# Two-layer graph network with edge gathers, scatter-adds and node normalisation

A Trainium2 kernel in raw Bass, and a series of changes to it. Each change is traced through the code, then its result is given.

The kernel runs two edge phases of `NG` = 28 groups, each of `U` = 7 tiles of 128 edges, and after each of them a node phase of `NB` = 49 blocks. In an edge phase gpsimd gathers node rows by indirect DMA, vector, tensor and scalar form the messages, and gpsimd adds them into DRAM accumulators with accumulating indirect DMAs that trail the gathers by two groups. Rows that repeat within a tile are summed through the `same` matrix, and the first edge phase sends the repeats to spare rows. Many buffers come in pairs chosen by the parity of the group, block or tile, and buffers of later phases reuse the bytes of `phase_1` and `phase_2`. Only counted semaphores order the engines; `count`, `slot_count` and `landed_3` turn a group index into the value to await.

## The inputs

The reference program's inputs, by name, type and shape:

~~~text
x: float32 [100000, 32]
src: int32 [25000]
dst: int32 [25000]
edge_attr_3: float32 [25000, 3]
edge_weight: float32 [25000]
edge_weight1: float32 [25000, 1]
L0_gnn_W1: float32 [96, 32]
L0_gnn_b1: float32 [32]
L0_gnn_W2: float32 [32, 32]
L0_gnn_b2: float32 [32]
L0_gnn_W3: float32 [32, 32]
L0_gnn_b3: float32 [32]
L0_gnn_W4: float32 [32, 32]
L0_gnn_b4: float32 [32]
L1_gnn_w1: float32 [1, 64]
L1_gnn_b1: float32 [64]
L1_gnn_w2: float32 [64, 384]
L1_gnn_b2: float32 [384]
~~~

## The kernel

This version passes the check below.

~~~python
from contextlib import ExitStack
from math import sqrt
import concourse.bass as bass
from concourse import mybir
F32 = mybir.dt.float32
I32 = mybir.dt.int32
ALU = mybir.AluOpType
ACT = mybir.ActivationFunctionType
AX_X = mybir.AxisListType.X
P = 128
N, E, D = 100000, 25000, 32
J = 4
WIN = P * J
NW = -(-N // WIN)
NPAD = NW * WIN
NT = -(-E // P)
U = 7
NG = NT // U
HALF = NT // 2
BW = 4
NB = NW // BW
BC = BW * P
PAD_NODE = N + P
EPS = 1e-5
HID, RC = 64, 384
assert NT == NW and NG * U == NT and NG % 2 == 0 and NB * BW == NW and NB % 2 == 1
assert PAD_NODE + NT * P - E <= NPAD
C_00 = 0.25
C_10 = sqrt(3.0 / 32.0)
C_11_0 = sqrt(1.0 / 32.0)
C_11_1 = sqrt(3.0 / 64.0)
C_11_2 = 0.375
def count(g, per, off=0):
    i, k = g
    return i * (2 * per) + (k * per + off)
def slot_count(g, per):
    i, k = g
    return i * per + (k // 2 + 1) * per
def wait(eng, sem, value):
    if isinstance(value, int) and value <= 0:
        return
    eng.wait_ge(sem, value)
def over_pairs(eng, step, n):
    step((0, 0))
    step((0, 1))
    with eng.Fori(0, n // 2 - 1) as i:
        step((i, 2))
        step((i, 3))
    if n % 2:
        step((n // 2 - 1, 2))
def staged(eng, stages, n):
    lag = len(stages)
    def step(s, ends=False):
        for k in reversed(range(lag)):
            if stages[k] and (not ends or 0 <= s[1] - k < n):
                stages[k]((s[0], s[1] - k))
    peeled = lag + 1 + (lag + 1) % 2
    pairs = (n - peeled) // 2
    for s in range(peeled):
        step((0, s), ends=True)
    with eng.Fori(0, pairs) as i:
        step((i, peeled))
        step((i, peeled + 1))
    for s in range(peeled + 2 * pairs, n + lag - 1):
        step((0, s), ends=True)
def act_copy(act, out, in_):
    return act.activation(out, in_, ACT.Copy)
def wait_here(pool, sem, value, passed):
    if isinstance(value, int):
        return wait(pool, sem, value)
    pool.wait_ge(sem, value)
    pool.sem_inc(passed, 1)
class Chain:
    def __init__(self, eng, sem, per):
        self.eng, self.sem, self.per = eng, sem, per
    def begin(self, g):
        self.g, self.n = g, 0
    def mark(self, instruction):
        instruction.then_inc(self.sem, 1)
        self.n += 1
    def need(self, back=0):
        wait(self.eng, self.sem, count(self.g, self.per, self.n - back))
    def end(self):
        assert self.n == self.per, (self.n, self.per)
def gnn_kernel(nc, x, src, dst, ea, ew, ew1, W1, b1, W2, b2, W3, b3, W4, b4, rw1, rb1, rw2, rb2, out):
    x_w = x.rearrange("(w p j) f -> p w (j f)", p=P, j=J)
    out_w = out.rearrange("(w p j) f -> p w (j f)", p=P, j=J)
    def dram(name):
        return nc.dram_tensor(name, (NPAD, D), F32, kind="Internal").ap()
    def windows(a):
        return a.rearrange("(w p j) f -> p w (j f)", p=P, j=J)
    acc_in, acc_out, xc_d, x1_d = dram("acc_in"), dram("acc_out"), dram("xc_d"), dram("x1_d")
    acc_l1 = [dram("acc_l1a"), dram("acc_l1b")]
    with ExitStack() as ctx:
        def sb(name, shape, dt=F32):
            return ctx.enter_context(nc.sbuf_tensor(name, shape, dt))
        phase_1, phase_2 = ExitStack(), ExitStack()
        def sb1(name, shape, dt=F32):
            return phase_1.enter_context(nc.sbuf_tensor(name, shape, dt))
        def sb2(name, shape, dt=F32):
            return phase_2.enter_context(nc.sbuf_tensor(name, shape, dt))
        def sem(name):
            return ctx.enter_context(nc.semaphore(name))
        def pair(make, name, *a):
            return [make(f"{name}{h}", *a) for h in range(2)]
        res = sb("res", [P, NW, P])
        ident = sb("ident", [P, P])
        lower = sb("lower", [P, P])
        zeros = sb("zeros", [P, 512])
        neg_half = sb("neg_half", [P, BW * J])
        tr_i = sb("tr_i", [P, 1], I32)
        tr_f = sb("tr_f", [P, 1])
        key_f = sb("key_f", [P, 2, NT])
        key_i = sb("key_i", [P, 2, NT + U], I32)
        to_spare = sb("to_spare", [P, 2, NT])
        w1e = sb("w1e", [P, NT])
        dir5 = sb("dir5", [P, NT, 5])
        sdst_all = sb("sdst_all", [P, NT + U], I32)
        w1ab = sb("w1ab", [2 * D, D])
        w1c = sb("w1c", [P, P])
        wl = [sb(f"wl{n}", [P, P]) for n in range(3)]
        centre = sb("centre", [P, P])
        centred = sb("centred", [P, P])
        bias = sb("bias", [P, 4])
        rw1c = sb("rw1c", [HID, 2])
        rw_raw = sb("rw_raw", [HID + 1, RC])
        rw = sb("rw", [HID + 1, 24, 16])
        rw_t = sb("rw_t", [HID + 1, 8, 8])
        rows_d = pair(sb, "rows_d", [P, U, P], I32)
        gidx = pair(sb, "gidx", [P, 2, U], I32)
        sidx = pair(sb, "sidx", [P, 2, U], I32)
        gat = pair(sb, "gat", [P, 2, U, D])
        same = sb("same", [P, 2, U, P])
        idx_rows = sb1("idx_rows", [HALF, 2, 2, P], I32)
        val_rows = sb1("val_rows", [HALF, 6, 2, P])
        ea_rows = sb1("ea_rows", [HALF, 2, P * 3])
        rel = sb1("rel", [P, NT, 3])
        relsq = sb1("relsq", [P, NT, 3])
        rnorm = sb1("rnorm", [P, NT])
        rsum = sb1("rsum", [P, NT])
        rinv = sb1("rinv", [P, NT])
        rows_s = pair(sb1, "rows_s", [P, U, P], I32)
        wmsg = sb1("wmsg", [P, 2, U, D])
        earlier = sb1("earlier", [P, 2, U, P])
        dups = sb1("dups", [P, 2, U])
        spare_step = sb1("spare_step", [P, 2, U])
        row_f = sb1("row_f", [P, 2, U])
        msg_t = sb1("msg_t", [2 * D, U, P])
        pay = pair(sb1, "pay", [P, 2, U, D])
        xw = pair(sb1, "xw", [P, U, P])
        xt = sb1("xt", [P, U, P])
        xmean = sb1("xmean", [P, U * J])
        xcen = pair(sb1, "xcen", [P, U, P])
        phase_1.close()
        ld_a = pair(sb, "ld_a", [P, BC])
        ld_b = pair(sb, "ld_b", [P, BC])
        ld_c = pair(sb, "ld_c", [P, BC])
        pre = pair(sb, "pre", [P, BC])
        yc = pair(sb, "yc", [P, BC])
        ysq = pair(sb, "ysq", [P, BC])
        ssq = sb("ssq", [P, BW * J])
        rstd = sb("rstd", [P, BW * J])
        rz = pair(sb, "rz", [P, BW * J])
        vz = pair(sb, "vz", [P, BW * J])
        dz = pair(sb, "dz", [P, BW * J])
        hid = [pair(sb2, f"hid{n}_", [P, BC]) for n in range(4)]
        phase_2.close()
        arow = pair(sb, "arow", [HID, U * P])
        ht = pair(sb, "ht", [HID + 1, U * P])
        feat5 = sb("feat5", [P, U, 8, 5])
        fd = pair(sb, "fd", [P, U, 2, 8])
        fk = pair(sb, "fk", [P, U, 3, 2, 8])
        dprod = sb("dprod", [P, U, 8, 3])
        kp = sb("kp", [P, 2, U, 8, 3])
        prod_s = pair(sb, "prod_s", [P, 16, 16])
        prod_v = pair(sb, "prod_v", [P, 8, 3, 16])
        red_s = sb("red_s", [P, U, 16])
        red_v = sb("red_v", [P, U, 8, 3])
        rq = sb("rq", [P, U, 8, 3])
        msg1 = pair(sb, "msg1", [P, U, D])
        pay1 = pair(sb, "pay1", [P, U, D])
        psum = [ctx.enter_context(nc.psum_tensor(f"bank{n}", [P, 512], F32)) for n in range(8)]
        def two_banks(n):
            return lambda k: psum[n + k // 4][:, (k % 4) * P:(k % 4 + 1) * P]
        s_const = sem("s_const")
        s_fill = sem("s_fill")
        s_wld = sem("s_wld")
        s_eld = sem("s_eld")
        s_zero = sem("s_zero")
        s_zero1 = sem("s_zero1")
        s_erow = sem("s_erow")
        s_ecol = sem("s_ecol")
        s_prep = sem("s_prep")
        s_passed = sem("s_passed")
        s_sum = sem("s_sum")
        s_norm = sem("s_norm")
        s_ready = sem("s_ready")
        s_wchain = sem("s_wchain")
        s_wprep = sem("s_wprep")
        block = ctx.enter_context(nc.Block())
        a_rows = pair(sem, "a_rows")
        a_xw = pair(sem, "a_xwin")
        a_xst = pair(sem, "a_xst")
        a_idx = sem("a_idx")
        a_gat = pair(sem, "a_gat")
        a_same = sem("a_same")
        a_sidx = sem("a_sidx")
        a_xcen = sem("a_xcen")
        a_wmsg = sem("a_wmsg")
        a_dve = sem("a_dve")
        a_xt_p = sem("a_xt_p")
        a_msg_p = sem("a_msg_p")
        a_xw1_p = sem("a_xw1_p")
        a_pay_p = sem("a_pay_p")
        a_xt = sem("a_xt")
        a_msg = sem("a_msg")
        a_xw1 = sem("a_xw1")
        a_pay = sem("a_pay")
        a_sc = [sem("a_sc_in"), sem("a_sc_out")]
        m_ld = pair(sem, "m_ld")
        m_xc = pair(sem, "m_xc")
        m_sum1 = sem("m_sum1")
        m_pre = sem("m_pre")
        m_mm = [sem(f"m_mm{n}") for n in range(5)]
        m_act = [sem(f"m_act{n}") for n in range(4)]
        m_y = sem("m_y")
        m_sq = sem("m_sq")
        m_ssq = sem("m_ssq")
        m_var = sem("m_var")
        m_rs = sem("m_rs")
        m_x1 = sem("m_x1")
        m_st = sem("m_st")
        c_rows = pair(sem, "c_rows")
        c_arow = pair(sem, "c_arow")
        c_ones = sem("c_ones")
        c_gidx = sem("c_gidx")
        c_sidx = sem("c_sidx")
        c_red = sem("c_red")
        c_gat = pair(sem, "c_gat")
        c_same = sem("c_same")
        c_dve = sem("c_dve")
        c_feat = sem("c_feat")
        c_fk = sem("c_fk")
        c_ht = sem("c_ht")
        c_r = sem("c_r")
        c_use = sem("c_use")
        c_msg = sem("c_msg")
        c_pay_p = sem("c_pay_p")
        c_pay = sem("c_pay")
        c_sc = [sem("c_sc_a"), sem("c_sc_b")]
        z_ld = pair(sem, "z_ld")
        z_n = sem("z_n")
        z_sum = sem("z_sum")
        z_dve = sem("z_dve")
        z_y = sem("z_y")
        z_sq = sem("z_sq")
        z_var = sem("z_var")
        z_root = sem("z_root")
        z_r = sem("z_r")
        z_out = sem("z_out")
        z_st = pair(sem, "z_st")
        def landed_3(g, c, more=0):
            i, k = g
            in_pair = [(h + t) % 2 for h in range(k % 2 + 1) for t in range(U)].count(c)
            return i * (16 * U) + 16 * ((k // 2) * U + in_pair + more)
        N_WLD = 16 * (8 * J + 5)
        @block.sync
        def _(sp):
            half = lambda a: a.rearrange("(c r) q -> r c q", c=2)
            sp.dma_start(idx_rows[:, 0], half(src)).then_inc(s_eld, 16)
            sp.dma_start(idx_rows[:, 1], half(dst)).then_inc(s_eld, 16)
            sp.dma_start(val_rows[:, 2], half(ew1)).then_inc(s_eld, 16)
            sp.dma_start(ea_rows[:, :, :], half(ea)).then_inc(s_eld, 16)
            sp.wait_ge(s_fill, 6)
            def load_1(g):
                h = g[1] % 2
                t0 = count(g, U)
                wait(sp, a_same, count(g, 2, -2))
                for rows, a in ((rows_s[h], src), (rows_d[h], dst)):
                    sp.dma_start(rows[:, :, :], a[bass.ds(t0, U), :].partition_broadcast(P)).then_inc(a_rows[h], 16)
                wait(sp, a_xt_p, count(g, 1, -1))
                wait(sp, a_xcen, count(g, 1, -1))
                sp.dma_start(xw[h][:, :, :], x_w[:, bass.ds(t0, U), :]).then_inc(a_xw[h], 16)
            load_1((0, 0))
            for n, wt in enumerate((W1[2 * D:3 * D, :], W2, W3, W4)):
                for j in range(J):
                    s = slice(D * j, D * j + D)
                    sp.dma_start((w1c, *wl)[n][s, s], wt).then_inc(s_wld, 16)
            for n, b in enumerate((b1, b2, b3, b4)):
                for j in range(J):
                    sp.dma_start(bias[D * j:D * j + D, n:n + 1], b).then_inc(s_wld, 16)
            sp.dma_start(w1ab[:, :], W1[0:2 * D, :]).then_inc(s_wld, 16)
            sp.dma_start(rw1c[:, 0:1], rw1).then_inc(s_wld, 16)
            sp.dma_start(rw1c[:, 1:2], rb1).then_inc(s_wld, 16)
            sp.dma_start(rw_raw[0:HID, :], rw2).then_inc(s_wld, 16)
            sp.dma_start(rw_raw[HID:HID + 1, :], rb2).then_inc(s_wld, 16)
            def store_1(g):
                h = g[1] % 2
                sp.wait_ge(a_xcen, count(g, 1, 1))
                sp.dma_start(windows(xc_d)[:, bass.ds(count(g, U), U), :], xcen[h][:, :, :]).then_inc(a_xst[h], 16)
            def step_1(g):
                load_1((g[0], g[1] + 1))
                store_1(g)
            step_1((0, 0))
            with sp.Fori(0, NG // 2 - 1) as i:
                step_1((i, 1))
                step_1((i, 2))
            store_1((0, NG - 1))
            for h in range(2):
                sp.wait_ge(a_xst[h], 16 * NG // 2)
            for s in a_sc:
                sp.wait_ge(s, 16 * NT)
            def load_2(b):
                h = b[1] % 2
                ws = bass.ds(count(b, BW), BW)
                wait(sp, m_pre, count(b, 1, -1))
                for buf, a in ((ld_a[h], acc_in), (ld_b[h], acc_out)):
                    sp.dma_start(buf[:, :].rearrange("p (w c) -> p w c", w=BW), windows(a)[:, ws, :]).then_inc(m_ld[h], 16)
            def load_xc_2(b):
                h = b[1] % 2
                ws = bass.ds(count(b, BW), BW)
                wait(sp, m_y, count(b, 1, -1))
                sp.dma_start(ld_c[h][:, :].rearrange("p (w c) -> p w c", w=BW), windows(xc_d)[:, ws, :]).then_inc(m_xc[h], 16)
            def store_2(b):
                ws = bass.ds(count(b, BW), BW)
                sp.wait_ge(m_x1, count(b, 1, 1))
                sp.dma_start(windows(x1_d)[:, ws, :], res[:, ws, :]).then_inc(m_st, 16)
            staged(sp, [load_2, None, None, None, None, load_xc_2] + [None] * 4 + [store_2], NB)
            def load_3(g):
                h = g[1] % 2
                t0 = count(g, U)
                wait(sp, c_same, count(g, 1, -1))
                sp.dma_start(rows_d[h][:, :, :], dst[bass.ds(t0, U), :].partition_broadcast(P)).then_inc(c_rows[h], 16)
                wait(sp, c_ht, count(g, 1, -1))
                sp.dma_start(arow[h][:, :].rearrange("p (t q) -> p t q", t=U),
                             ew[bass.ds(t0, U), :].partition_broadcast(HID)).then_inc(c_arow[h], 16)
            over_pairs(sp, load_3, NG)
            for s in c_sc:
                sp.wait_ge(s, 16 * NT // 2)
            def load_4(b):
                h = b[1] % 2
                wait(sp, z_sum, count(b, 1, -1))
                for buf, a in ((ld_a[h], acc_l1[0]), (ld_b[h], acc_l1[1])):
                    sp.dma_start(buf[:, :].rearrange("p (w c) -> p w c", w=BW),
                                 windows(a)[:, bass.ds(count(b, BW), BW), :]).then_inc(z_ld[h], 16)
            def store_4(b):
                h = b[1] % 2
                sp.wait_ge(z_out, count(b, 1, 1))
                sp.dma_start(out_w[:, bass.ds(count(b, BW), BW), :],
                             ysq[h][:, :].rearrange("p (w c) -> p w c", w=BW)).then_inc(z_st[h], 16)
            staged(sp, [load_4, None, None, None, None, store_4], NB)
            sp.wait_ge(z_st[0], 16 * (NB // 2 + 1))
            sp.wait_ge(z_st[1], 16 * (NB // 2))
        @block.gpsimd
        def _(pool):
            pool.memset(ident[:, :], 0.0).then_inc(s_const, 1)
            pool.memset(lower[:, :], 1.0).then_inc(s_const, 1)
            pool.iota(tr_i[:, :], [[0, 1]], base=N, channel_multiplier=1).then_inc(s_const, 1)
            pool.memset(neg_half[:, :], -0.5).then_inc(s_const, 1)
            pool.wait_ge(s_const, 4)
            pool.affine_select(out=ident[:, :], in_=ident[:, :], compare_op=ALU.not_equal, fill=1.0, base=0,
                               pattern=[[-1, P]], channel_multiplier=1).then_inc(s_const, 1)
            pool.affine_select(out=lower[:, :], in_=lower[:, :], compare_op=ALU.is_gt, fill=0.0, base=0,
                               pattern=[[-1, P]], channel_multiplier=1).then_inc(s_const, 1)
            def gather(h, c, k, table, sem_):
                pool.indirect_dma_start(gat[h][:, c, k, :], None, table,
                                        bass.IndirectOffsetOnAxis(ap=gidx[h][:, c, k:k + 1], axis=0)).then_inc(sem_, 16)
            def scatter_1(g, c, k):
                h = g[1] % 2
                wait_here(pool, a_sc[c], count(g, 16 * U, 16 * k), s_passed)
                pool.indirect_dma_start((acc_in, acc_out)[c], bass.IndirectOffsetOnAxis(ap=sidx[h][:, 1 - c, k:k + 1], axis=0),
                                        pay[h][:, c, k, :], None, compute_op=ALU.add).then_inc(a_sc[c], 16)
            def ready_1(g):
                wait_here(pool, a_pay, count(g, 1, 1), s_passed)
                wait_here(pool, a_sidx, count(g, 1, 1), s_passed)
            def step_1(g, first=False):
                h = g[1] % 2
                before = (g[0], g[1] - 2)
                wait_here(pool, a_idx, count(g, 1, 1), s_passed)
                wait_here(pool, a_wmsg, count(g, 1, -1), s_passed)
                for k in range(U):
                    gather(h, 0, k, x, a_gat[h])
                    if not first:
                        if k == 0:
                            ready_1(before)
                        scatter_1(before, 0, k)
                    gather(h, 1, k, x, a_gat[h])
                    if not first:
                        scatter_1(before, 1, k)
            step_1((0, 0), first=True)
            step_1((0, 1), first=True)
            pool.wait_ge(s_zero, 32)
            step_1((0, 2))
            step_1((0, 3))
            with pool.Fori(0, NG // 2 - 2) as i:
                step_1((i, 4))
                step_1((i, 5))
            for g in (NG - 2, NG - 1):
                ready_1((0, g))
                for k in range(U):
                    scatter_1((0, g), 0, k)
                    scatter_1((0, g), 1, k)
            for s in a_sc:
                pool.wait_ge(s, 16 * NT)
            pool.wait_ge(a_xw1, 2 * NG)
            def step_2(b):
                h = b[1] % 2
                pool.wait_ge(m_ld[h], slot_count(b, 32))
                wait(pool, m_mm[0], count(b, 1, -1))
                pool.tensor_tensor(ld_a[h][:, :], ld_a[h][:, :], ld_b[h][:, :], ALU.add).then_inc(m_sum1, 1)
                pool.wait_ge(m_sum1, count(b, 1, 1))
                pool.tensor_tensor(pre[h][:, :].rearrange("p (w c) -> p w c", w=BW), ld_a[h][:, :].rearrange("p (w c) -> p w c", w=BW),
                                   res[:, bass.ds(count(b, BW), BW), :], ALU.add).then_inc(m_pre, 1)
            def root_2(b):
                h = b[1] % 2
                pool.wait_ge(m_var, count(b, 1, 1))
                wait(pool, m_x1, count(b, 1, -1))
                pool.tensor_tensor(rz[h][:, :], vz[h][:, :], neg_half[:, :], ALU.pow).then_inc(m_rs, 1)
            staged(pool, [step_2] + [None] * 7 + [root_2], NB)
            def scatter_3(g, k):
                h = g[1] % 2
                c = (h + k) % 2
                earlier_3 = [(h + a) % 2 for a in range(k)].count(c)
                wait_here(pool, c_sc[c], landed_3((g[0], g[1] - 1), c, earlier_3), s_passed)
                pool.indirect_dma_start(acc_l1[c], bass.IndirectOffsetOnAxis(ap=sidx[h][:, 0, k:k + 1], axis=0),
                                        pay1[h][:, k, :], None, compute_op=ALU.add).then_inc(c_sc[c], 16)
            def step_3(g, first=False):
                h = g[1] % 2
                before = (g[0], g[1] - 2)
                wait_here(pool, c_gidx, count(g, 1, 1), s_passed)
                wait_here(pool, c_fk, count(g, 1, -1), s_passed)
                for k in range(U):
                    gather(h, 0, k, x1_d, c_gat[h])
                    if not first:
                        if k == 0:
                            wait_here(pool, c_pay, count(before, 1, 1), s_passed)
                            wait_here(pool, c_sidx, count(before, 1, 1), s_passed)
                        scatter_3(before, k)
            pool.wait_ge(m_st, 16 * NB)
            pool.wait_ge(s_zero1, 32)
            step_3((0, 0), first=True)
            step_3((0, 1), first=True)
            step_3((0, 2))
            step_3((0, 3))
            with pool.Fori(0, NG // 2 - 2) as i:
                step_3((i, 4))
                step_3((i, 5))
            pool.wait_ge(c_pay, NG)
            pool.wait_ge(c_sidx, NG)
            for g in (NG - 2, NG - 1):
                for k in range(U):
                    scatter_3((0, g), k)
            for s in c_sc:
                pool.wait_ge(s, 16 * NT // 2)
            def add_4(b):
                h = b[1] % 2
                pool.wait_ge(z_ld[h], slot_count(b, 32))
                wait(pool, z_y, count(b, 1, -1))
                pool.tensor_tensor(pre[h][:, :], ld_a[h][:, :], ld_b[h][:, :], ALU.add).then_inc(z_sum, 1)
            def norm_4(b):
                h = b[1] % 2
                pool.wait_ge(z_r, count(b, 1, 1))
                wait(pool, z_st[h], slot_count(b, 16) - 16)
                pool.tensor_tensor(ysq[h][:, :].rearrange("p (n f) -> p n f", f=D), yc[h][:, :].rearrange("p (n f) -> p n f", f=D),
                                   rz[h][:, :].unsqueeze(2).broadcast_to([P, BW * J, D]), ALU.mult).then_inc(z_out, 1)
            staged(pool, [add_4, None, None, norm_4], NB)
        @block.scalar
        def _(act):
            act.wait_ge(s_fill, 1)
            for n, a in enumerate((acc_in, acc_out, *acc_l1)):
                act.dma_start(a.rearrange("(p a c) f -> p a (c f)", p=P, c=16),
                              zeros[:, :].unsqueeze(1).broadcast_to([P, NPAD // P // 16, 512])
                              ).then_inc(s_zero if n < 2 else s_zero1, 16)
            act.wait_ge(s_sum, 1)
            act.activation(rnorm[:, :], rsum[:, :], ACT.Sqrt).then_inc(s_norm, 1)
            act.wait_ge(s_wld, N_WLD)
            def step_1(g):
                h = g[1] % 2
                act.wait_ge(a_xt_p, count(g, 1, 1))
                wait(act, a_xw1_p, count(g, 1))
                act_copy(act, xt[:, 0:4, :], psum[0][:, :]).then_inc(a_xt, 1)
                act_copy(act, xt[:, 4:U, :], psum[1][:, 0:3 * P]).then_inc(a_xt, 1)
                act.wait_ge(a_msg_p, count(g, 1, 1))
                wait(act, a_pay_p, count(g, 1))
                act_copy(act, msg_t[:, 0:4, :], psum[2][0:2 * D, :]).then_inc(a_msg, 1)
                act_copy(act, msg_t[:, 4:U, :], psum[3][0:2 * D, 0:3 * P]).then_inc(a_msg, 1)
                act.wait_ge(a_xw1_p, count(g, 1, 1))
                w0 = count(g, U)
                act_copy(act, res[:, bass.ds(w0, 4), :], psum[4][:, :].rearrange("p (w c) -> p w c", w=4)).then_inc(a_xw1, 1)
                act_copy(act, res[:, bass.ds(w0 + 4, 3), :], psum[5][:, 0:3 * P].rearrange("p (w c) -> p w c", w=3)).then_inc(a_xw1, 1)
                act.wait_ge(a_pay_p, count(g, 1, 1))
                for s in a_sc:
                    wait(act, s, count(g, 16 * U, -16 * U))
                act_copy(act, pay[h][:, 0], psum[6][:, 0:U * D].rearrange("p (t f) -> p t f", t=U))
                act_copy(act, pay[h][:, 1], psum[7][:, 0:U * D].rearrange("p (t f) -> p t f", t=U)).then_inc(a_pay, 1)
            over_pairs(act, step_1, NG)
            def tanh(n, b):
                h = b[1] % 2
                act.wait_ge(m_mm[n], count(b, 1, 1))
                wait(act, m_mm[n + 1], count(b, 1, -1))
                act.activation(hid[n][h][:, :], psum[n][:, :], ACT.Tanh, bias=bias[:, n:n + 1]).then_inc(m_act[n], 1)
            def square_2(b):
                h = b[1] % 2
                act.wait_ge(m_y, count(b, 1, 1))
                wait(act, m_x1, count(b, 1, -1))
                act.activation(ysq[h][:, :], yc[h][:, :], ACT.Square, scale=D ** -0.5).then_inc(m_sq, 1)
            staged(act, [lambda b, n=n: tanh(n, b) for n in range(4)] + [None, square_2], NB)
            def step_3(g):
                h = g[1] % 2
                act.wait_ge(c_arow[h], slot_count(g, 16))
                wait(act, c_r, count(g, U, -U))
                act.activation(ht[h][0:HID, :], arow[h][:, :], ACT.Relu, bias=rw1c[:, 1:2], scale=rw1c[:, 0:1]).then_inc(c_ht, 1)
                act.wait_ge(c_gat[h], slot_count(g, 16 * U))
                wait(act, c_fk, count(g, 1))
                vec = gat[h][:, 0, :, 8:32].rearrange("p t (v i) -> p t v i", i=3)
                act_copy(act, feat5[:, :, :, 0:3], vec)
                act_copy(act, feat5[:, :, :, 3:5], vec[:, :, :, 0:2])
                wait(act, c_use, count(g, U, -U))
                act_copy(act, fd[h][:, :, 0, :], gat[h][:, 0, :, 0:8])
                for i in range(3):
                    last = act_copy(act, fk[h][:, :, i, 0, :], vec[:, :, :, i])
                last.then_inc(c_feat, 1)
            def copy_3(g):
                h = g[1] % 2
                act.wait_ge(c_pay_p, count(g, 1, 1))
                for c in range(2):
                    wait(act, c_sc[c], landed_3((g[0], g[1] - 2), c))
                act_copy(act, pay1[h][:, :, :], psum[7][:, 0:U * D].rearrange("p (t f) -> p t f", t=U)).then_inc(c_pay, 1)
            step_3((0, 0))
            step_3((0, 1))
            copy_3((0, 0))
            with act.Fori(0, NG // 2 - 1) as i:
                step_3((i, 2))
                copy_3((i, 1))
                step_3((i, 3))
                copy_3((i, 2))
            copy_3((0, NG - 1))
            def square_4(b):
                h = b[1] % 2
                act.wait_ge(z_y, count(b, 1, 1))
                wait(act, z_var, count(b, 1, -1))
                act.activation(ld_c[h][:, :], yc[h][:, :], ACT.Square, scale=D ** -0.5).then_inc(z_sq, 1)
            def root_4(b):
                h = b[1] % 2
                act.wait_ge(z_var, count(b, 1, 1))
                wait(act, z_r, count(b, 1, -1))
                act.activation(dz[h][:, :], vz[h][:, :], ACT.Sqrt).then_inc(z_root, 1)
            staged(act, [square_4, root_4], NB)
        @block.tensor
        def _(pe):
            pe.wait_ge(s_const, 6)
            pe.wait_ge(s_erow, 1)
            for n in range(6):
                for c in range(2):
                    col = (n % 2) * NT + c * HALF
                    ins = pe.transpose(psum[n // 2][:, col:col + HALF], val_rows[:, n, c, :], ident[0:HALF, 0:HALF])
            ins.then_inc(s_ecol, 1)
            pe.wait_ge(s_ready, 1)
            pe.wait_ge(s_wld, N_WLD)
            def step_1(g):
                h = g[1] % 2
                pe.wait_ge(a_xw[h], slot_count(g, 16))
                wait(pe, a_xt, count(g, 2))
                for k in range(U):
                    ins = pe.transpose(two_banks(0)(k), xw[h][:, k, :], ident[:, :])
                ins.then_inc(a_xt_p, 1)
                pe.wait_ge(a_xt, count(g, 2, 2))
                wait(pe, a_xw1, count(g, 2))
                for k in range(U):
                    ins = pe.matmul(two_banks(4)(k), xt[:, k, :], w1c[:, :], start=True, stop=True)
                ins.then_inc(a_xw1_p, 1)
                pe.wait_ge(a_same, count(g, 2, 2))
                pe.wait_ge(a_wmsg, count(g, 1, 1))
                wait(pe, a_msg, count(g, 2))
                for k in range(U):
                    for c in range(2):
                        ins = pe.matmul(two_banks(2)(k)[D * c:D * c + D, :], wmsg[:, c, k, :], same[:, 1 - c, k, :],
                                        start=True, stop=True)
                ins.then_inc(a_msg_p, 1)
                pe.wait_ge(a_msg, count(g, 2, 2))
                wait(pe, a_pay, count(g, 1))
                for c in range(2):
                    for k in range(U):
                        ins = pe.matmul(psum[6 + c][:, D * k:D * k + D], msg_t[D * c:D * c + D, k, :],
                                        w1ab[D * c:D * c + D, :], start=True, stop=True)
                ins.then_inc(a_pay_p, 1)
            over_pairs(pe, step_1, NG)
            pe.wait_ge(a_xw1, 2 * NG)
            pe.wait_ge(a_pay, NG)
            pe.wait_ge(a_msg, 2 * NG)
            def turn(b):
                h = b[1] % 2
                pe.wait_ge(m_pre, count(b, 1, 1))
                wait(pe, m_act[0], count(b, 1))
                for w in range(BW):
                    ins = pe.transpose(psum[0][:, P * w:P * w + P], pre[h][:, P * w:P * w + P], ident[:, :])
                ins.then_inc(m_mm[0], 1)
            def layer(n, b):
                h = b[1] % 2
                pe.wait_ge(m_act[n - 1], count(b, 1, 1))
                wait(pe, m_act[n], count(b, 1))
                pe.matmul(psum[n][:, :], wl[n - 1][:, :], hid[n - 1][h][:, :], start=True, stop=True).then_inc(m_mm[n], 1)
            def back(b):
                h = b[1] % 2
                pe.wait_ge(m_act[3], count(b, 1, 1))
                wait(pe, m_y, count(b, 1))
                for w in range(BW):
                    ins = pe.matmul(psum[4][:, P * w:P * w + P], hid[3][h][:, P * w:P * w + P], centre[:, :],
                                    start=True, stop=True)
                ins.then_inc(m_mm[4], 1)
            staged(pe, [turn] + [lambda b, n=n: layer(n, b) for n in range(1, 4)] + [back], NB)
            pe.wait_ge(s_wprep, 1)
            for s in m_act:
                pe.wait_ge(s, NB)
            pe.wait_ge(m_y, NB)
            pe.wait_ge(c_ones, 2)
            def radial(g, k):
                h = g[1] % 2
                if k == 0:
                    pe.wait_ge(c_ht, count(g, 1, 1))
                wait(pe, c_use, count(g, U, k + 1 - U))
                pe.matmul(psum[k][:, 0:RC], ht[h][:, P * k:P * k + P], rw[:, :, :].rearrange("p a b -> p (a b)"),
                          start=True, stop=True).then_inc(c_r, 1)
            def sum_3(g):
                h = g[1] % 2
                pe.wait_ge(c_same, count(g, 1, 1))
                pe.wait_ge(c_msg, count(g, 1, 1))
                wait(pe, c_pay, count(g, 1))
                for k in range(U):
                    ins = pe.matmul(psum[7][:, D * k:D * k + D], same[:, h, k, :], msg1[h][:, k, :], start=True, stop=True)
                ins.then_inc(c_pay_p, 1)
            def step_3(g, first=False):
                for k in range(U):
                    radial(g, k)
                    if k == 2 and not first:
                        sum_3((g[0], g[1] - 1))
            step_3((0, 0), first=True)
            step_3((0, 1))
            with pe.Fori(0, NG // 2 - 1) as i:
                step_3((i, 2))
                step_3((i, 3))
            sum_3((0, NG - 1))
        @block.vector
        def _(dve):
            dve.memset(zeros[:, :], 0.0).then_inc(s_fill, 1)
            for t in (w1c, *wl):
                dve.memset(t[:, :], 0.0).then_inc(s_fill, 1)
            dve.memset(centre[:, :], 0.0).then_inc(s_fill, 1)
            dve.memset(key_i[:, :, NT:NT + U], 0).then_inc(s_fill, 1)
            dve.memset(sdst_all[:, NT:NT + U], 0).then_inc(s_fill, 1)
            dve.wait_ge(s_fill, 8)
            for j in range(J):
                s = slice(D * j, D * j + D)
                dve.memset(centre[s, s], -1.0 / D).then_inc(s_fill, 1)
            dve.wait_ge(s_fill, 12)
            dve.wait_ge(s_const, 6)
            dve.tensor_tensor(centred[:, :], centre[:, :], ident[:, :], ALU.add).then_inc(s_fill, 1)
            dve.wait_ge(s_fill, 13)
            dve.tensor_copy(centre[:, :], centred[:, :]).then_inc(s_fill, 1)
            dve.tensor_copy(tr_f[:, :], tr_i[:, :]).then_inc(s_fill, 1)
            dve.wait_ge(s_eld, 64)
            dve.tensor_copy(val_rows[:, 0:2], idx_rows[:, :, :, :])
            e3 = ea_rows[:, :, :].rearrange("r c (q i) -> r c q i", i=3)
            for n, i in enumerate((1, 2, 0)):
                ins = dve.tensor_copy(val_rows[:, 3 + n], e3[:, :, :, i])
            ins.then_inc(s_erow, 1)
            dve.wait_ge(s_ecol, 1)
            prep = Chain(dve, s_prep, 10)
            prep.begin((0, 0))
            keys = psum[0][:, 0:2 * NT].rearrange("p (c t) -> p c t", c=2)
            prep.mark(dve.tensor_copy(key_f[:, :, :], keys))
            prep.mark(dve.tensor_copy(key_i[:, :, 0:NT], keys))
            dve.wait_ge(s_fill, 15)
            prep.mark(dve.tensor_scalar(to_spare[:, :, :], keys, -1.0, tr_f[:, :], ALU.mult, ALU.add))
            prep.mark(dve.tensor_copy(w1e[:, :], psum[1][:, 0:NT]))
            prep.mark(dve.tensor_copy(rel[:, :, 0], psum[1][:, NT:2 * NT]))
            prep.mark(dve.tensor_copy(rel[:, :, 1:3], psum[2][:, 0:2 * NT].rearrange("p (c t) -> p t c", c=2)))
            prep.need()
            prep.mark(dve.tensor_tensor(relsq[:, :, :], rel[:, :, :], rel[:, :, :], ALU.mult))
            prep.need()
            dve.tensor_reduce(rsum[:, :], relsq[:, :, :], AX_X, ALU.add).then_inc(s_sum, 1)
            dve.wait_ge(s_norm, 1)
            prep.mark(dve.reciprocal(rinv[:, :], rnorm[:, :]))
            prep.need()
            prep.mark(dve.tensor_tensor(dir5[:, :, 0:3], rel[:, :, :], rinv[:, :].unsqueeze(2).broadcast_to([P, NT, 3]), ALU.mult))
            prep.need()
            prep.mark(dve.tensor_copy(dir5[:, :, 3:5], dir5[:, :, 0:2]))
            prep.end()
            prep.need()
            dve.tensor_copy(gidx[0][:, :, :], key_i[:, :, 0:U]).then_inc(a_idx, 1)
            dve.wait_ge(a_idx, 1)
            dve.memset(row_f[:, :, :], 0.0).then_inc(s_ready, 1)
            ch = Chain(dve, a_dve, 6)
            def step_1(g):
                h = g[1] % 2
                t0 = count(g, U)
                ts = bass.ds(t0, U)
                ch.begin(g)
                dve.wait_ge(a_rows[h], slot_count(g, 32))
                wait(dve, a_msg_p, count(g, 1))
                for c, rows in enumerate((rows_s[h], rows_d[h])):
                    dve.tensor_tensor(same[:, c], rows[:, :, :], key_f[:, c, ts].unsqueeze(2).broadcast_to([P, U, P]),
                                      ALU.is_equal).then_inc(a_same, 1)
                dve.wait_ge(a_same, count(g, 2, 2))
                for c in range(2):
                    ch.mark(dve.tensor_tensor(earlier[:, c], same[:, c], lower[:, :].unsqueeze(1).broadcast_to([P, U, P]), ALU.mult))
                ch.need()
                ch.mark(dve.tensor_reduce(dups[:, :, :], earlier[:, :, :, :], AX_X, ALU.add))
                ch.need()
                ch.mark(dve.scalar_tensor_tensor(out=spare_step[:, :, :], in0=dups[:, :, :], scalar=1.0,
                                                 in1=to_spare[:, :, ts], op0=ALU.min, op1=ALU.mult))
                ch.need()
                ch.mark(dve.tensor_tensor(row_f[:, :, :], spare_step[:, :, :], key_f[:, :, ts], ALU.add))
                ch.need()
                wait(dve, a_gat[1 - h], slot_count((g[0], g[1] - 1), 32 * U))
                dve.tensor_copy(gidx[1 - h][:, :, :], key_i[:, :, bass.ds(t0 + U, U)]).then_inc(a_idx, 1)
                dve.wait_ge(a_xw[h], slot_count(g, 16))
                xn = xw[h][:, :, :].rearrange("p w (j f) -> p (w j) f", f=D)
                ch.mark(dve.tensor_reduce(xmean[:, :], xn, AX_X, ALU.add))
                ch.need()
                wait(dve, a_xst[h], slot_count(g, 16) - 16)
                dve.scalar_tensor_tensor(out=xcen[h][:, :, :].rearrange("p w (j f) -> p (w j) f", f=D),
                                         in0=xmean[:, :].unsqueeze(2).broadcast_to([P, U * J, D]), scalar=-1.0 / D, in1=xn,
                                         op0=ALU.mult, op1=ALU.add).then_inc(a_xcen, 1)
                dve.wait_ge(a_gat[h], slot_count(g, 32 * U))
                dve.tensor_tensor(wmsg[:, :, :, :], gat[h][:, :, :, :],
                                  w1e[:, ts].unsqueeze(1).unsqueeze(3).broadcast_to([P, 2, U, D]), ALU.mult
                                  ).then_inc(a_wmsg, 1)
                for s in a_sc:
                    wait(dve, s, count(g, 16 * U, -16 * U))
                dve.tensor_copy(sdst_all[:, ts], row_f[:, 1, :])
                dve.tensor_copy(sidx[h][:, :, :], row_f[:, :, :]).then_inc(a_sidx, 1)
                ch.end()
            over_pairs(dve, step_1, NG)
            dve.wait_ge(s_wld, N_WLD)
            b = [rw_raw[:, 64 * n:64 * n + 64].rearrange("p (u v) -> p u v", v=8) for n in range(3)]
            b11 = rw_raw[:, 192:384].rearrange("p (u v k) -> p u v k", v=8, k=3)
            dve.tensor_scalar(rw[:, 0:8, 0:8], b[0], C_00, None, ALU.mult)
            dve.tensor_scalar(rw[:, 0:8, 8:16], b[1], C_00, None, ALU.mult)
            dve.tensor_scalar(rw[:, 8:16, 0:8], b[2], C_10, None, ALU.mult)
            dve.tensor_scalar(rw[:, 8:16, 8:16], b11[:, :, :, 2], C_11_2, None, ALU.mult)
            dve.tensor_scalar(rw[:, 16:24, 8:16], b11[:, :, :, 1], C_11_1, None, ALU.mult)
            dve.tensor_scalar(rw_t[:, :, :], b11[:, :, :, 2], -C_11_2 / 3.0, None, ALU.mult).then_inc(s_wchain, 1)
            dve.wait_ge(s_wchain, 1)
            dve.scalar_tensor_tensor(out=rw[:, 16:24, 0:8], in0=b11[:, :, :, 0], scalar=C_11_0, in1=rw_t[:, :, :],
                                     op0=ALU.mult, op1=ALU.add).then_inc(s_wprep, 1)
            def nodes(a):
                return a.rearrange("p (n f) -> p n f", f=D)
            def add_2(b):
                h = b[1] % 2
                dve.wait_ge(m_mm[4], count(b, 1, 1))
                dve.wait_ge(m_xc[h], slot_count(b, 16))
                wait(dve, m_x1, count(b, 1, -1))
                dve.tensor_tensor(yc[h][:, :], psum[4][:, :], ld_c[h][:, :], ALU.add).then_inc(m_y, 1)
            def var_2(b):
                h = b[1] % 2
                dve.wait_ge(m_sq, count(b, 1, 1))
                dve.tensor_reduce(ssq[:, :], nodes(ysq[h][:, :]), AX_X, ALU.add).then_inc(m_ssq, 1)
                dve.wait_ge(m_ssq, count(b, 1, 1))
                wait(dve, m_rs, count(b, 1, -1))
                dve.tensor_scalar(vz[h][:, :], ssq[:, :], EPS, None, ALU.add).then_inc(m_var, 1)
            def scale_2(b):
                h = b[1] % 2
                dve.wait_ge(m_rs, count(b, 1, 1))
                dve.tensor_tensor(res[:, bass.ds(count(b, BW), BW), :].rearrange("p w (j f) -> p (w j) f", f=D), nodes(yc[h][:, :]),
                                  rz[h][:, :].unsqueeze(2).broadcast_to([P, BW * J, D]), ALU.mult).then_inc(m_x1, 1)
            staged(dve, [add_2, var_2, scale_2], NB)
            for h in range(2):
                dve.memset(ht[h][HID:HID + 1, :], 1.0).then_inc(c_ones, 1)
            dve.tensor_copy(gidx[0][:, 0, :], key_i[:, 0, 0:U]).then_inc(c_gidx, 1)
            cch = Chain(dve, c_dve, 2)
            def reduce_3(g, k):
                q = k % 2
                dve.wait_ge(c_use, count(g, U, k + 1))
                dve.tensor_reduce(red_s[:, k, :], prod_s[q][:, :, :], AX_X, ALU.add)
                dve.tensor_reduce(red_v[:, k, :, :], prod_v[q][:, :, :, :], AX_X, ALU.add).then_inc(c_red, 1)
            def step_3(g):
                h = g[1] % 2
                t0 = count(g, U)
                ts = bass.ds(t0, U)
                cch.begin(g)
                wait(dve, c_gat[1 - h], slot_count((g[0], g[1] - 1), 16 * U))
                dve.tensor_copy(gidx[1 - h][:, 0, :], key_i[:, 0, bass.ds(t0 + U, U)]).then_inc(c_gidx, 1)
                dve.wait_ge(c_rows[h], slot_count(g, 16))
                wait(dve, c_pay_p, count(g, 1, -1))
                dve.tensor_tensor(same[:, h], rows_d[h][:, :, :], key_f[:, 1, ts].unsqueeze(2).broadcast_to([P, U, P]),
                                  ALU.is_equal).then_inc(c_same, 1)
                dve.wait_ge(c_feat, count(g, 1, 1))
                def along(a):
                    return dir5[:, ts, a:a + 3].unsqueeze(2).broadcast_to([P, U, 8, 3])
                dve.tensor_tensor(dprod[:, :, :, :], feat5[:, :, :, 0:3], along(0), ALU.mult)
                dve.tensor_tensor(kp[:, 0], feat5[:, :, :, 2:5], along(1), ALU.mult)
                cch.mark(dve.tensor_tensor(kp[:, 1], feat5[:, :, :, 1:4], along(2), ALU.mult))
                cch.need()
                dve.tensor_reduce(fd[h][:, :, 1, :], dprod[:, :, :, :], AX_X, ALU.add)
                dve.tensor_tensor(fk[h][:, :, :, 1, :].rearrange("p t i v -> p t v i"), kp[:, 0], kp[:, 1],
                                  ALU.subtract).then_inc(c_fk, 1)
                dve.wait_ge(c_fk, count(g, 1, 1))
                for k in range(U):
                    q = k % 2
                    dve.wait_ge(c_r, count(g, U, k + 1))
                    wait(dve, c_red, count(g, U, max(k - 1, 0)))
                    r_s = psum[k][:, 0:256].rearrange("p (u v) -> p u v", v=16)
                    r_v = psum[k][:, 256:384].rearrange("p (u v) -> p u v", v=16)
                    dve.tensor_tensor(prod_s[q][:, :, :], r_s, fd[h][:, k].rearrange("p a v -> p (a v)").unsqueeze(1).broadcast_to([P, 16, 16]),
                                      ALU.mult)
                    dve.tensor_tensor(prod_v[q][:, :, :, :], r_v.unsqueeze(2).broadcast_to([P, 8, 3, 16]),
                                      fk[h][:, k].rearrange("p i a v -> p i (a v)").unsqueeze(1).broadcast_to([P, 8, 3, 16]),
                                      ALU.mult).then_inc(c_use, 1)
                    if k >= 1:
                        reduce_3(g, k - 1)
                reduce_3(g, U - 1)
                dve.wait_ge(c_red, count(g, U, U))
                cch.mark(dve.tensor_tensor(rq[:, :, :, :], red_s[:, :, 8:16].unsqueeze(3).broadcast_to([P, U, 8, 3]), along(0), ALU.mult))
                cch.need()
                dve.tensor_copy(msg1[h][:, :, 0:8], red_s[:, :, 0:8])
                dve.tensor_tensor(msg1[h][:, :, 8:32].rearrange("p t (u i) -> p t u i", i=3), rq[:, :, :, :], red_v[:, :, :, :],
                                  ALU.add).then_inc(c_msg, 1)
                for c in range(2):
                    wait(dve, c_sc[c], landed_3((g[0], g[1] - 2), c))
                dve.tensor_copy(sidx[h][:, 0, :], sdst_all[:, ts]).then_inc(c_sidx, 1)
                cch.end()
            over_pairs(dve, step_3, NG)
            zch = Chain(dve, z_dve, 2)
            def add_4(b):
                h = b[1] % 2
                r = res[:, bass.ds(count(b, BW), BW), :]
                zch.begin(b)
                dve.wait_ge(z_sum, count(b, 1, 1))
                wait(dve, z_out, count(b, 1, -1))
                wait(dve, z_sq, count(b, 1, -1))
                zch.mark(dve.tensor_tensor(pre[h][:, :].rearrange("p (w c) -> p w c", w=BW),
                                           pre[h][:, :].rearrange("p (w c) -> p w c", w=BW), r, ALU.add))
                zch.need()
                zch.mark(dve.tensor_reduce(ssq[:, :], nodes(pre[h][:, :]), AX_X, ALU.add))
                zch.need()
                dve.scalar_tensor_tensor(out=nodes(yc[h][:, :]), in0=ssq[:, :].unsqueeze(2).broadcast_to([P, BW * J, D]),
                                         scalar=-1.0 / D, in1=nodes(pre[h][:, :]), op0=ALU.mult, op1=ALU.add).then_inc(z_y, 1)
                zch.end()
            def norm_4(b):
                h = b[1] % 2
                dve.wait_ge(z_sq, count(b, 1, 1))
                dve.tensor_reduce(rstd[:, :], nodes(ld_c[h][:, :]), AX_X, ALU.add).then_inc(z_n, 1)
                dve.wait_ge(z_n, count(b, 1, 1))
                dve.tensor_scalar(vz[h][:, :], rstd[:, :], EPS, None, ALU.add).then_inc(z_var, 1)
            def inverse_4(b):
                h = b[1] % 2
                dve.wait_ge(z_root, count(b, 1, 1))
                wait(dve, z_out, count(b, 1, -1))
                dve.reciprocal(rz[h][:, :], dz[h][:, :]).then_inc(z_r, 1)
            staged(dve, [add_4, norm_4, inverse_4], NB)
_INS = ["x", "src", "dst", "edge_attr_3", "edge_weight", "edge_weight1",
        "L0_gnn_W1", "L0_gnn_b1", "L0_gnn_W2", "L0_gnn_b2", "L0_gnn_W3", "L0_gnn_b3", "L0_gnn_W4", "L0_gnn_b4",
        "L1_gnn_w1", "L1_gnn_b1", "L1_gnn_w2", "L1_gnn_b2"]
def kernel(**inputs):
    import numpy as np
    import concourse.bacc as bacc
    from concourse.bass_utils import run_bass_kernel_spmd
    a = {n: np.asarray(inputs[n]) for n in _INS}
    more = NT * P - E
    a["x"] = np.concatenate([a["x"], np.zeros((NPAD - N, D), a["x"].dtype)])
    spare = np.arange(PAD_NODE, PAD_NODE + more)
    for n in ("src", "dst"):
        a[n] = np.concatenate([a[n], spare.astype(a[n].dtype)]).reshape(NT, P)
    a["edge_attr_3"] = np.concatenate([a["edge_attr_3"], np.ones((more, 3), a["edge_attr_3"].dtype)]).reshape(NT, P * 3)
    for n in ("edge_weight", "edge_weight1"):
        v = a[n].reshape(-1)
        a[n] = np.concatenate([v, np.zeros(more, v.dtype)]).reshape(NT, P)
    for n in ("L0_gnn_b1", "L0_gnn_b2", "L0_gnn_b3", "L0_gnn_b4", "L1_gnn_b1"):
        a[n] = a[n].reshape(-1, 1)
    a["L1_gnn_w1"] = a["L1_gnn_w1"].reshape(-1, 1)
    a["L1_gnn_b2"] = a["L1_gnn_b2"].reshape(1, -1)
    nc = bacc.Bacc("TRN2", target_bir_lowering=False, num_devices=1)
    arrays, args = {}, []
    for n in _INS:
        v = np.ascontiguousarray(a[n])
        arrays[f"in_{n}"] = v
        args.append(nc.dram_tensor(f"in_{n}", v.shape, mybir.dt.from_np(v.dtype), kind="ExternalInput").ap())
    out = nc.dram_tensor("out", (NPAD, D), F32, kind="ExternalOutput").ap()
    gnn_kernel(nc, *args, out)
    r = run_bass_kernel_spmd(nc, [arrays], core_ids=[0])
    return r.results[0]["out"][:N]
~~~

## The check

Each version is built for the chip and then run in the instruction-level simulator with its race detector on. The run must end, and the outputs must be finite and agree with the reference within bounds. A version can fail by a data race (a PSUM bank conflict among them), a semaphore race, a deadlock, NaN or inf, wrong values, a read of memory that it has not written, or a refusal by the build. The simulator fills memory that was never written with NaN and refuses most reads of bytes that still belong to an earlier tile.

## Change 1, to the kernel above

~~~diff
--- before.py
+++ after.py
@@ -375,7 +375,7 @@
                 wait_here(pool, a_sidx, count(g, 1, 1), s_passed)
             def step_1(g, first=False):
                 h = g[1] % 2
-                before = (g[0], g[1] - 2)
+                before = (g[0], g[1] - 1)
                 wait_here(pool, a_idx, count(g, 1, 1), s_passed)
                 wait_here(pool, a_wmsg, count(g, 1, -1), s_passed)
                 for k in range(U):
@@ -388,18 +388,15 @@
                     if not first:
                         scatter_1(before, 1, k)
             step_1((0, 0), first=True)
-            step_1((0, 1), first=True)
             pool.wait_ge(s_zero, 32)
-            step_1((0, 2))
-            step_1((0, 3))
-            with pool.Fori(0, NG // 2 - 2) as i:
-                step_1((i, 4))
-                step_1((i, 5))
-            for g in (NG - 2, NG - 1):
-                ready_1((0, g))
-                for k in range(U):
-                    scatter_1((0, g), 0, k)
-                    scatter_1((0, g), 1, k)
+            step_1((0, 1))
+            with pool.Fori(0, NG // 2 - 1) as i:
+                step_1((i, 2))
+                step_1((i, 3))
+            ready_1((0, NG - 1))
+            for k in range(U):
+                scatter_1((0, NG - 1), 0, k)
+                scatter_1((0, NG - 1), 1, k)
             for s in a_sc:
                 pool.wait_ge(s, 16 * NT)
             pool.wait_ge(a_xw1, 2 * NG)
@@ -426,7 +423,7 @@
                                         pay1[h][:, k, :], None, compute_op=ALU.add).then_inc(c_sc[c], 16)
             def step_3(g, first=False):
                 h = g[1] % 2
-                before = (g[0], g[1] - 2)
+                before = (g[0], g[1] - 1)
                 wait_here(pool, c_gidx, count(g, 1, 1), s_passed)
                 wait_here(pool, c_fk, count(g, 1, -1), s_passed)
                 for k in range(U):
@@ -439,17 +436,14 @@
             pool.wait_ge(m_st, 16 * NB)
             pool.wait_ge(s_zero1, 32)
             step_3((0, 0), first=True)
-            step_3((0, 1), first=True)
-            step_3((0, 2))
-            step_3((0, 3))
-            with pool.Fori(0, NG // 2 - 2) as i:
-                step_3((i, 4))
-                step_3((i, 5))
+            step_3((0, 1))
+            with pool.Fori(0, NG // 2 - 1) as i:
+                step_3((i, 2))
+                step_3((i, 3))
             pool.wait_ge(c_pay, NG)
             pool.wait_ge(c_sidx, NG)
-            for g in (NG - 2, NG - 1):
-                for k in range(U):
-                    scatter_3((0, g), k)
+            for k in range(U):
+                scatter_3((0, NG - 1), k)
             for s in c_sc:
                 pool.wait_ge(s, 16 * NT // 2)
             def add_4(b):
@@ -712,6 +706,10 @@
                 ch.need()
                 ch.mark(dve.tensor_tensor(row_f[:, :, :], spare_step[:, :, :], key_f[:, :, ts], ALU.add))
                 ch.need()
+                for s in a_sc:
+                    wait(dve, s, count(g, 16 * U, -16 * U))
+                dve.tensor_copy(sdst_all[:, ts], row_f[:, 1, :])
+                dve.tensor_copy(sidx[h][:, :, :], row_f[:, :, :]).then_inc(a_sidx, 1)
                 wait(dve, a_gat[1 - h], slot_count((g[0], g[1] - 1), 32 * U))
                 dve.tensor_copy(gidx[1 - h][:, :, :], key_i[:, :, bass.ds(t0 + U, U)]).then_inc(a_idx, 1)
                 dve.wait_ge(a_xw[h], slot_count(g, 16))
@@ -726,10 +724,6 @@
                 dve.tensor_tensor(wmsg[:, :, :, :], gat[h][:, :, :, :],
                                   w1e[:, ts].unsqueeze(1).unsqueeze(3).broadcast_to([P, 2, U, D]), ALU.mult
                                   ).then_inc(a_wmsg, 1)
-                for s in a_sc:
-                    wait(dve, s, count(g, 16 * U, -16 * U))
-                dve.tensor_copy(sdst_all[:, ts], row_f[:, 1, :])
-                dve.tensor_copy(sidx[h][:, :, :], row_f[:, :, :]).then_inc(a_sidx, 1)
                 ch.end()
             over_pairs(dve, step_1, NG)
             dve.wait_ge(s_wld, N_WLD)
@@ -781,6 +775,9 @@
                 cch.begin(g)
                 wait(dve, c_gat[1 - h], slot_count((g[0], g[1] - 1), 16 * U))
                 dve.tensor_copy(gidx[1 - h][:, 0, :], key_i[:, 0, bass.ds(t0 + U, U)]).then_inc(c_gidx, 1)
+                for c in range(2):
+                    wait(dve, c_sc[c], landed_3((g[0], g[1] - 2), c))
+                dve.tensor_copy(sidx[h][:, 0, :], sdst_all[:, ts]).then_inc(c_sidx, 1)
                 dve.wait_ge(c_rows[h], slot_count(g, 16))
                 wait(dve, c_pay_p, count(g, 1, -1))
                 dve.tensor_tensor(same[:, h], rows_d[h][:, :, :], key_f[:, 1, ts].unsqueeze(2).broadcast_to([P, U, P]),
@@ -799,7 +796,6 @@
                 for k in range(U):
                     q = k % 2
                     dve.wait_ge(c_r, count(g, U, k + 1))
-                    wait(dve, c_red, count(g, U, max(k - 1, 0)))
                     r_s = psum[k][:, 0:256].rearrange("p (u v) -> p u v", v=16)
                     r_v = psum[k][:, 256:384].rearrange("p (u v) -> p u v", v=16)
                     dve.tensor_tensor(prod_s[q][:, :, :], r_s, fd[h][:, k].rearrange("p a v -> p (a v)").unsqueeze(1).broadcast_to([P, 16, 16]),
@@ -816,9 +812,6 @@
                 dve.tensor_copy(msg1[h][:, :, 0:8], red_s[:, :, 0:8])
                 dve.tensor_tensor(msg1[h][:, :, 8:32].rearrange("p t (u i) -> p t u i", i=3), rq[:, :, :, :], red_v[:, :, :, :],
                                   ALU.add).then_inc(c_msg, 1)
-                for c in range(2):
-                    wait(dve, c_sc[c], landed_3((g[0], g[1] - 2), c))
-                dve.tensor_copy(sidx[h][:, 0, :], sdst_all[:, ts]).then_inc(c_sidx, 1)
                 cch.end()
             over_pairs(dve, step_3, NG)
             zch = Chain(dve, z_dve, 2)
~~~

The change makes each scatter on gpsimd trail its gathers by one group instead of two in both edge phases, fills `sidx` earlier on vector, and drops the `c_red` wait in `step_3`. Two things are to be checked: whether `prod_s[q]` and `prod_v[q]` are rewritten only after `reduce_3` has read them, and whether the `c_pay` value gpsimd awaits in `step_3` is reachable before that group's remaining gathers.

In vector's `step_3`, `q = k % 2`, so tile 2 rewrites the `prod_s[0]` and `prod_v[0]` of tile 0. Their reader, `reduce_3(g, 0)`, is issued at the end of iteration 1, and `c_red` counts its completion. Iteration 2 now awaits only `c_r` at 3, which tensor raises in group 0 without any wait on `c_use`. Vector's latest wait on its own work is `c_use` at 1, the products of tile 0. No wait holds the write of `prod_s[0]` behind the `tensor_reduce` that reads it, which is a data race in group 0.

Gpsimd's `step_3((0, 1))` issues one gather and then awaits `c_pay` at 1. Scalar raises that in `copy_3((0, 0))`, queued behind its own `step_3((0, 1))`, which awaits `c_gat[1]` at 16 × 7 = 112. One gather gives 16, and the other six stand behind gpsimd's wait. This circle is a second fault, a deadlock.

The race is met first: all of group 0's gathers go out without that wait, and vector reaches tile 2 of group 0 on them alone.

Verdict: it fails with a data race.

Result: the version failed with a data race.

~~~text
RaceCondition: Single-core race (core 0)
WRITE(prod_s0) without proper synchronization with prior op READ(prod_s0) which is DVE instruction #615, but this WRITE is only synchronized with DVE instructions through #612.
Prior Instruction I-2926 : DVE TensorReduce wait:S[c_use]>=1 out=[dt.float32@red_s_set:[[112, 128], [1, 16]]] in=[dt.float32@prod_s0_set:[[256, 128], [16, 16], [1, 16]]] op=AluOpType.add axis=AxisListType.X 
Current Instruction I-2929 : DVE TensorTensor wait:S[c_r]>=3 out=[dt.float32@prod_s0_set:[[256, 128], [1, 256]]] in=[dt.float32@bank2_set:[[512, 128], [1, 256]], dt.float32@fd0_set+32:[[112, 128], [0, 16], [1, 16]]] op=AluOpType.mult 
~~~

## Change 2, to the kernel above

~~~diff
--- before.py
+++ after.py
@@ -781,6 +781,9 @@
                 cch.begin(g)
                 wait(dve, c_gat[1 - h], slot_count((g[0], g[1] - 1), 16 * U))
                 dve.tensor_copy(gidx[1 - h][:, 0, :], key_i[:, 0, bass.ds(t0 + U, U)]).then_inc(c_gidx, 1)
+                for c in range(2):
+                    wait(dve, c_sc[c], landed_3((g[0], g[1] - 2), c))
+                dve.tensor_copy(sidx[h][:, 0, :], sdst_all[:, ts]).then_inc(c_sidx, 1)
                 dve.wait_ge(c_rows[h], slot_count(g, 16))
                 wait(dve, c_pay_p, count(g, 1, -1))
                 dve.tensor_tensor(same[:, h], rows_d[h][:, :, :], key_f[:, 1, ts].unsqueeze(2).broadcast_to([P, U, P]),
~~~

The change adds to vector's `step_3` a second copy of `sdst_all` into `sidx[h]`, with its own `c_sc` waits and `c_sidx` increment, near the start of the group. Two things are to be checked: whether the `c_sidx` counts gpsimd awaits still stand for the group it scatters, and whether every write of `sidx[h]` is ordered before the `scatter_3` calls that read it.

Each pass of vector's `step_3` now increments `c_sidx` twice, 56 times over 28 groups. Gpsimd still awaits one per group, with `count(before, 1, 1)` in its steps and `pool.wait_ge(c_sidx, NG)` at the tail. The value 28 is reached when group 13 ends, so the counts no longer stand for the group being scattered.

The second write of `sidx[h]` remains after the `tensor_tensor` that increments `c_msg`. In `step_3(g)` gpsimd also awaits `c_gidx` at g + 1, which vector raises in group g − 1, after both writes for the scattered group g − 2. The tail has no such wait for group 27. It has `pool.wait_ge(c_pay, NG)`, reached through `copy_3`, `sum_3` and the `c_msg` of group 27. The last copy into `sidx[1]` comes after that `c_msg`, so `scatter_3` of group 27 can read `sidx[1]` while it is written.

That is a data race. Both copies store the same indices, so the fault is one of order and not of values.

Verdict: it fails with a data race.

Result: the version failed with a data race.

~~~text
RaceCondition: Single-core race (core 0)
READ(sidx1) without proper synchronization with prior op WRITE(sidx1) which is DVE instruction #1722, but this READ is only synchronized with DVE instructions through #1721.
Prior Instruction I-3624 : DVE TensorCopy wait:S[c_sc_b]>=R[DVE_tmp_3353] out=[dt.int32@sidx1_set:[[14, 128], [1, 7]]] in=[dt.int32@sdst_all_set:R[DVE_tmp_3511][[203, 128], [1, 7]]]  update:S[c_sidx]++1
Current Instruction I-1681 :  PL DMACopy out=[dt.float32@acc_l1b_set:[[32, 100352], [1, 32]]] in=[dt.float32@pay11_set:[[224, 128], [1, 32]], dt.int32@sidx1_set:[[14, 128], [1, 1]], R[Pool_last_index_1679]] queue=qPoolDynamic mode=Copy oob_is_err=True cce_op=AluOpType.add single_packet=False ant_dge_precooked=False  update:S[c_sc_b]+=16
~~~

## Change 3, to the kernel above

~~~diff
--- before.py
+++ after.py
@@ -648,14 +648,16 @@
             dve.memset(centre[:, :], 0.0).then_inc(s_fill, 1)
             dve.memset(key_i[:, :, NT:NT + U], 0).then_inc(s_fill, 1)
             dve.memset(sdst_all[:, NT:NT + U], 0).then_inc(s_fill, 1)
-            dve.wait_ge(s_fill, 8)
+            for h in range(2):
+                dve.memset(ht[h][HID:HID + 1, :], 1.0).then_inc(s_fill, 1)
+            dve.wait_ge(s_fill, 10)
             for j in range(J):
                 s = slice(D * j, D * j + D)
                 dve.memset(centre[s, s], -1.0 / D).then_inc(s_fill, 1)
-            dve.wait_ge(s_fill, 12)
+            dve.wait_ge(s_fill, 14)
             dve.wait_ge(s_const, 6)
             dve.tensor_tensor(centred[:, :], centre[:, :], ident[:, :], ALU.add).then_inc(s_fill, 1)
-            dve.wait_ge(s_fill, 13)
+            dve.wait_ge(s_fill, 15)
             dve.tensor_copy(centre[:, :], centred[:, :]).then_inc(s_fill, 1)
             dve.tensor_copy(tr_f[:, :], tr_i[:, :]).then_inc(s_fill, 1)
             dve.wait_ge(s_eld, 64)
~~~

The change adds memsets of the last row of both `ht` buffers to vector's setup, counted on `s_fill`, and raises three of the `s_fill` waits by two. Two things are to be checked: whether the `s_fill` wait before `to_spare` is computed covers the write of `tr_f`, and whether the early `ht` memsets are ordered against every access to first-phase buffers that share those bytes.

`s_fill` now counts ten memsets, four from `centre` blocks and one from `centred`, 15 in all; the copies into `centre` and `tr_f` make 16 and 17. `dve.wait_ge(s_fill, 15)` therefore no longer counts `tr_f`. After that copy vector issues four copies into `val_rows`; the last raises `s_erow`, tensor's transposes await it and raise `s_ecol`, and vector awaits that before `to_spare`. The Trainium skill, "VectorE: DVE Perf Modes", states that one intervening DVE op removes a stale same-engine read; six stand here.

By sizes in call order from the base freed by `phase_1.close()`, `ht` takes bytes 32,256 to 39,424. There lay the end of `earlier`, `dups`, `spare_step`, `row_f`, `msg_t` and `pay[0]`. Sync's `idx_rows` to `rows_s` end by 25,568, and `xw` begins at 41,888. Vector first writes the first four after its wait at 10. Scalar writes `msg_t` and `pay`, and later the `hid` buffers that also cover these bytes, behind tensor's wait on `s_ready`, raised later still. The memsets counted on `c_ones` still rewrite both rows before tensor reads them.

Verdict: it passes the check.

Result: the version passed the check.
